# Causal attention, second attention over prediction errors, layer norms, routed experts

A Trainium2 kernel in Tile, and a series of changes to it. Each change is traced through the code, then its result is given.

The code fixes T at 512 and C at 256, so NB and NG are 4; `step(n)` runs once per group of four heads, with n = 4b + g, and some times more after the last group, and interleaves stages of neighbouring groups. In step n, `maxima` serves group n, `augment` group n - 1, `scores` groups n - 2 and n - 3, and `normalize` group n - 3, while the output projection, the norms and the experts of sequence 0 follow further behind. TensorE runs in the order of the code into four PSUM tiles of two banks each; for the most part ScalarE takes the exponentials and copies, VectorE the maxima and normalizations, GpSimd the masks and sums, and DMAs spread the projected rows. The running maxima enter the score matmul as extra rows of `qm` against rows of -1 in `kk`. The tiles `q_t`, `kk_t`, `mx`, `v_pad` and `e_pad` are allocated once and reused by index, so the framework orders their reads and writes as the code states them, while tagged tiles wait for a free slot.

## The inputs

The reference program's inputs, by name, type and shape:

~~~text
L0_attn_x: float32 [32, 512, 256]
L0_attn_W_attn: float32 [256, 512]
L0_attn_b_attn: float32 [512]
L0_attn_W_k2: float32 [256, 256]
L0_attn_b_k2: float32 [256]
L0_attn_W_proj: float32 [256, 256]
L0_attn_b_proj: float32 [256]
L0_ffn_router_indices: int32 [512, 2]
L0_ffn_routing_weights: float32 [512, 8]
L0_ffn_gate_up_proj: float32 [8, 256, 512]
L0_ffn_gate_up_proj_bias: float32 [8, 512]
L0_ffn_down_proj: float32 [8, 256, 256]
L0_ffn_down_proj_bias: float32 [8, 256]
~~~

## The kernel

This version passes the check below.

~~~python
from contextlib import ExitStack
import concourse.bass as bass
import concourse.tile as tile
from concourse import mybir
from concourse.masks import make_identity
from concourse._compat import with_exitstack
F32 = mybir.dt.float32
BF16 = mybir.dt.bfloat16
I32 = mybir.dt.int32
AF = mybir.ActivationFunctionType
ALU = mybir.AluOpType
AX = mybir.AxisListType
P = 128
HD = 16
HS = 32
GH = 4
NH2 = 2
EPS = 1e-5
NEG = -3.0e38
ALPHA = 1.702
LIMIT = 7.0
@with_exitstack
def block_kernel(
    ctx: ExitStack,
    tc: tile.TileContext,
    x: bass.AP,
    xT: bass.AP,
    w_qkk2: bass.AP,
    b_qkk2: bass.AP,
    w_proj: bass.AP,
    b_proj: bass.AP,
    idx: bass.AP,
    rw: bass.AP,
    w_gu: bass.AP,
    b_gu: bass.AP,
    w_dn: bass.AP,
    b_dn: bass.AP,
    out: bass.AP,
):
    nc = tc.nc
    B, T, C = x.shape
    NB = T // P
    NC = C // P
    NG = C // (GH * HD)
    E = w_gu.shape[0]
    NF = w_gu.shape[3] // P
    M = idx.shape[0]
    assert M == T, "the experts' tokens are those of the first sequence"
    ctx.enter_context(tc.manual_schedule(engines={mybir.EngineType.PE}))
    const = ctx.enter_context(tc.tile_pool(name="const", bufs=1))
    seq = ctx.enter_context(tc.tile_pool(name="seq", bufs=2))
    grp = ctx.enter_context(tc.tile_pool(name="grp", bufs=3))
    work = ctx.enter_context(tc.tile_pool(name="work", bufs=2))
    small = ctx.enter_context(tc.tile_pool(name="small", bufs=4))
    psum = ctx.enter_context(tc.tile_pool(name="psum", bufs=4, space=bass.MemoryType.PSUM))
    def bank2(name):
        return psum.tile([P, 2, T], F32, tag="ps", name=name)
    wq_sb = const.tile([P, 3, NC, C], F32, name="wq_sb")
    for m in range(3):
        for c in range(NC):
            nc.sync.dma_start(
                wq_sb[:, m, c].rearrange("p (h d) -> p h d", d=HD),
                w_qkk2[m, c * P : (c + 1) * P].rearrange("p (h s) -> p h s", s=HS)[:, :, 0:HD],
            )
    bq_sb = const.tile([P, 3, NG], F32, name="bq_sb")
    nc.sync.dma_start(bq_sb, b_qkk2)
    bp_qk = const.tile([P, 3, NG // 2], F32, name="bp_qk")
    for h in range(2 * GH):
        nc.sync.dma_start(
            bp_qk[HD * h : HD * (h + 1)],
            b_qkk2[HS * (h % GH) : HS * (h % GH) + HD, :, h // GH :: 2],
        )
    q_t = [const.tile([P, T], F32, name=f"q_t{i}") for i in range(4)]
    kk_t = [const.tile([P, 2, T], F32, name=f"kk_t{i}") for i in range(6)]
    wp_sb = const.tile([P, NC, C], F32, name="wp_sb")
    nc.scalar.dma_start(wp_sb, w_proj.rearrange("(c p) f -> p c f", p=P))
    bp_sb = const.tile([P, C], F32, name="bp_sb")
    nc.scalar.dma_start(bp_sb, b_proj.broadcast_to([P, C]))
    bp2 = const.tile([P, C], F32, name="bp2")
    nc.vector.tensor_add(bp2, bp_sb, bp_sb)
    ident = const.tile([P, P], F32, name="ident")
    make_identity(nc, ident)
    mhalf = const.tile([P, NB], F32, name="mhalf")
    nc.gpsimd.memset(mhalf, -0.5)
    pick = const.tile([P, NB, P], BF16, name="pick")
    hide = const.tile([P, NB, 4, P], BF16, name="hide")
    nc.gpsimd.memset(pick, 0.0)
    nc.gpsimd.memset(hide, 0.0)
    for r in range(GH):
        rows = slice(HS * r, HS * (r + 1))
        for c in range(NB):
            nc.gpsimd.affine_select(
                pick[rows, c], pick[rows, c], pattern=[[-1, P]], compare_op=ALU.not_equal, fill=1.0,
                base=HS * c, channel_multiplier=1,
            )
            for k in range(4):
                nc.gpsimd.affine_select(
                    hide[rows, c, k], hide[rows, c, k], pattern=[[-1, P]], compare_op=ALU.is_ge, fill=NEG,
                    base=HS * c - k // 2, channel_multiplier=1,
                )
        nc.gpsimd.memset(hide[HS * r : HS * r + 1, 0, 3, 0:1], 0.0)
    v_pad = const.tile([P, NB, NG * GH, HS], F32, name="v_pad")
    e_pad = const.tile([P, NB, NG * GH, HS], F32, name="e_pad")
    for t in (v_pad, e_pad):
        nc.gpsimd.memset(t, 1.0)
    mx = [const.tile([P, NB, GH, HS], F32, name=f"mx{i}") for i in range(2)]
    for t in mx:
        nc.vector.memset(t, 0.0)
    zero = mx[0].rearrange("p n h s -> p (n h s)")
    for t in q_t:
        nc.scalar.activation(t, zero, AF.Identity, bias=bq_sb[:, 0, 0:1])
    for t in kk_t:
        for m in range(2):
            nc.scalar.activation(t[:, m], zero, AF.Identity, bias=bq_sb[:, 1 + m, 0:1])
    seqs = {}
    groups = {}
    def load(b):
        s = seqs[b] = {}
        s["xT"] = seq.tile([P, NC, T], F32, tag="xT", name=f"xT{b}")
        nc.sync.dma_start(s["xT"], xT[b].rearrange("(c p) t -> p c t", p=P))
        s["x"] = seq.tile([P, NB, C], F32, tag="x", name=f"x{b}")
        nc.sync.dma_start(s["x"], x[b].rearrange("(n p) c -> p n c", p=P))
    def load_next(b):
        s = seqs[b]
        s["xs"] = seq.tile([P, NB, C], F32, tag="xs", name=f"xs{b}")
        nc.sync.dma_start(s["xs"][:, 0 : NB - 1], x[b, 1 : T - P + 1].rearrange("(n p) c -> p n c", p=P))
        nc.sync.dma_start(s["xs"][0 : P - 1, NB - 1], x[b, T - P + 1 : T])
        nc.sync.dma_start(s["xs"][P - 1 : P, NB - 1], x[b, T - 1 : T])
    def prepare(n):
        b, g = divmod(n, NG)
        s = seqs[b]
        heads = slice(g * GH, (g + 1) * GH)
        nc.gpsimd.tensor_copy(
            v_pad[:, :, heads, 0:HD], s["x"].rearrange("p n (h d) -> p n h d", d=HD)[:, :, heads]
        )
    def project(two, m):
        b, half = divmod(two, NG // 2)
        ps = bank2(f"pj{two}_{m}")
        for c in range(NC):
            nc.tensor.matmul(
                ps[:, 0], wq_sb[:, m, c, half * P : (half + 1) * P], seqs[b]["xT"][:, c], start=(c == 0), stop=(c == NC - 1)
            )
        pk = work.tile([P, T], F32, tag=f"half{(two + m) % 2}", name=f"pk{two}_{m}", bufs=1)
        nc.scalar.activation(pk, ps[:, 0], AF.Identity, bias=bp_qk[:, m, half : half + 1])
        for k in range(2):
            n = 2 * two + k
            d = groups.setdefault(n, {})
            if m == 0:
                t = d["q"] = q_t[n % len(q_t)]
            else:
                d["kk"] = kk_t[n % len(kk_t)]
                t = d["kk"][:, m - 1]
            for h in range(GH):
                r = (GH * k + h) * HD
                nc.sync.dma_start(t[HS * h : HS * h + HD], pk[r : r + HD])
    units = [
        ([(3, 0, 1, 0)], 3, 1, (0, 1)),
        ([(2, 0, 1, 0), (0, 0, 1, 3)], 2, 1, (0, 2)),
        ([(1, 0, 2, 0)], 1, 2, (1, 3)),
        ([(3, 1, 1, 0)], 3, 1, (2, 3)),
        ([(2, 1, 1, 0), (0, 1, 1, 3)], 2, 1, (2, 4)),
    ]
    def maxima(n, u, pair):
        d = groups[n]
        parts, first, step, kinds = units[u]
        ps = bank2(f"sm{n}_{u}_{pair}")
        blocks = ps.rearrange("p h (k c) -> p h k c", c=P)
        heads = [(hh, slice(HS * (NH2 * pair + hh), HS * (NH2 * pair + hh + 1))) for hh in range(NH2)]
        for c in range(NB):
            for hh, rows in heads:
                nc.tensor.matmul(
                    blocks[:, hh, first::step, HS * c :],
                    pick[rows, c],
                    hide[rows, c, kinds[0] : kinds[1], HS * c :],
                    start=(c == 0),
                    stop=False,
                )
        for i, a, na, at in parts:
            nk = (i + 1) * P
            view = ps[:, :, at * P : at * P + na * nk].rearrange("p h (a k) -> p h a k", k=nk)
            order = [slice(i * P, nk), slice(0, i * P)] if i else [slice(0, P)]
            for keys in order:
                for hh, rows in heads:
                    nc.tensor.matmul(
                        view[:, hh, :, keys],
                        d["q"][rows, i * P : (i + 1) * P],
                        d["kk"][rows, a : a + na, keys],
                        start=False,
                        stop=(at == parts[-1][3] and keys == order[-1]),
                    )
        for i, a, na, at in parts:
            nk = (i + 1) * P
            view = ps[:, :, at * P : at * P + na * nk].rearrange("p h (a k) -> p h a k", k=nk)
            to = mx[n % 2][:, i, NH2 * pair : NH2 * (pair + 1), HD + a : HD + a + na]
            nc.vector.tensor_reduce(to, view, AX.X, ALU.max)
    def augment(n):
        d = groups[n]
        ps = bank2(f"mt{n}")
        for i in range(NB):
            nc.tensor.transpose(
                ps[:, 0, i * P : (i + 1) * P], mx[n % 2][:, i].rearrange("p h s -> p (h s)"), ident
            )
        d["qm"] = grp.tile([P, T], F32, tag="qm", name=f"qm{n}")
        nc.vector.tensor_add(d["qm"], ps[:, 0], d["q"])
    banks = [
        [(0, 2, 0), (1, 2, 2)],
        [(1, 0, 0)],
        [(1, 1, 0), (1, 3, 3)],
        [(0, 0, 0)],
        [(0, 1, 0), (0, 3, 3)],
    ]
    def scores(n, u, pair):
        parts = [p for p in banks[u] if 0 <= n - p[0] < n_all]
        if not parts:
            return
        ps = bank2(f"sc{n}_{u}_{pair}")
        pt = work.tile([P, NH2, T], F32, tag=f"pt{u}", name=f"pt{n}_{u}_{pair}")
        for a, j, at in parts:
            d = groups[n - a]
            nq = T - j * P
            d["pt", a, j, pair] = pt[:, :, at * P : at * P + nq]
            for hh in range(NH2):
                rows = slice(HS * (NH2 * pair + hh), HS * (NH2 * pair + hh + 1))
                nc.tensor.matmul(
                    ps[:, hh, at * P : at * P + nq],
                    d["kk"][rows, a, j * P : (j + 1) * P],
                    d["qm"][rows, j * P :],
                    start=True,
                    stop=True,
                )
        lo = parts[0][2] * P
        hi = parts[-1][2] * P + T - parts[-1][1] * P
        nc.scalar.activation(pt[:, :, lo:hi], ps[:, :, lo:hi], AF.Exp, scale=HD**-0.5)
        for a, j, at in parts:
            diag = pt[:, :, at * P : (at + 1) * P]
            nc.gpsimd.affine_select(
                diag, diag, pattern=[[0, NH2], [1, P]], compare_op=ALU.is_ge, fill=0.0, base=-a, channel_multiplier=-1
            )
    def values(n, a):
        b, g = divmod(n, NG)
        d = groups[n]
        vals = (v_pad, e_pad)[a]
        ps = bank2(f"av{n}_{a}")
        for j in range(NB):
            for h in range(GH):
                nc.tensor.matmul(
                    ps[HS * h : HS * (h + 1), 0, j * P :],
                    vals[:, j, g * GH + h, :],
                    d["pt", a, j, h // NH2][:, h % NH2],
                    start=(j == 0),
                    stop=(j == NB - 1),
                )
        avs = d["avs", a] = work.tile([P, T], F32, tag="avs", name=f"avs{n}_{a}")
        nc.scalar.copy(avs, ps[:, 0])
    def normalize(n, a):
        b, g = divmod(n, NG)
        d, s = groups[n], seqs[b]
        ps = bank2(f"yt{n}_{a}")
        for i in range(NB):
            nc.tensor.transpose(ps[:, 0, i * P : (i + 1) * P], d["avs", a][:, i * P : (i + 1) * P], ident)
        got = ps[:, 0].rearrange("p (n h s) -> p n h s", h=GH, s=HS)
        den = small.tile([P, NB, GH], F32, tag="den", name=f"den{n}_{a}")
        nc.vector.tensor_scalar_max(den, got[:, :, :, HD], 1e-30)
        rden = small.tile([P, NB, GH], F32, tag="rden", name=f"rden{n}_{a}")
        nc.vector.reciprocal(rden, den)
        rb = rden.unsqueeze(3).to_broadcast([P, NB, GH, HD])
        cols = slice(g * GH * HD, (g + 1) * GH * HD)
        def heads(t):
            return t[:, :, cols].rearrange("p n (h d) -> p n h d", d=HD)
        if a == 0:
            if g == 0:
                s["y"] = seq.tile([P, NB, C], F32, tag="y", name=f"y{b}")
            nc.vector.tensor_mul(heads(s["y"]), got[:, :, :, 0:HD], rb)
            nc.gpsimd.tensor_sub(e_pad[:, :, g * GH : (g + 1) * GH, 0:HD], heads(s["xs"]), heads(s["y"]))
        else:
            y2 = work.tile([P, NB, GH * HD], F32, tag="y2", name=f"y2_{n}")
            nc.vector.tensor_mul(y2.rearrange("p n (h d) -> p n h d", d=HD), got[:, :, :, 0:HD], rb)
            nc.gpsimd.tensor_add(s["y"][:, :, cols], s["y"][:, :, cols], y2)
            groups.pop(n)
    def norm(t, name):
        mv = small.tile([P, NB, 2], F32, tag="mv", name=f"mv{name}")
        for i in range(NB):
            stats = small.tile([P, nc.vector.BN_STATS_DIM], F32, tag="stats", name=f"st{name}_{i}")
            nc.vector.bn_stats(stats, t[:, i])
            nc.vector.bn_aggr(mv[:, i], stats)
        rstd = small.tile([P, NB], F32, tag="rstd", name=f"rs{name}")
        nc.gpsimd.tensor_scalar_add(rstd, mv[:, :, 1], EPS)
        nc.gpsimd.tensor_tensor(rstd, rstd, mhalf, ALU.pow)
        for i in range(NB):
            nc.vector.tensor_scalar(t[:, i], t[:, i], mv[:, i, 0:1], rstd[:, i : i + 1], ALU.subtract, ALU.mult)
    def second_norm(b, t):
        norm(t, f"b{b}")
        nc.sync.dma_start(out[b].rearrange("(n p) c -> p n c", p=P), t)
    def turn(b):
        s = seqs[b]
        s["xr"] = seq.tile([P, NB, C], F32, tag="xr", name=f"xr{b}", bufs=1)
        nc.sync.dma_start(s["xr"], x[b].rearrange("(n p) c -> p n c", p=P))
        nc.gpsimd.tensor_add(s["xr"], s["xr"], bp2.unsqueeze(1).to_broadcast([P, NB, C]))
        ysT = s["ysT"] = work.tile([P, NC, T], F32, tag="ysT", name=f"ysT{b}", bufs=1)
        ps = bank2(f"ys{b}")
        for c in range(NC):
            for i in range(NB):
                nc.tensor.transpose(ps[:, c, i * P : (i + 1) * P], s["y"][:, i, c * P : (c + 1) * P], ident)
        nc.scalar.copy(ysT, ps)
    def attended(b, half):
        s = seqs[b]
        if half == 0:
            pool = seq if b else const
            s["h"] = pool.tile([P, NB, C], F32, tag="h" if b else "h0", name=f"h{b}")
        ps = bank2(f"po{b}_{half}")
        two = slice(2 * half, 2 * half + 2)
        for i in range(2):
            for c in range(NC):
                nc.tensor.matmul(
                    ps[:, 0, i * C : (i + 1) * C],
                    s["ysT"][:, c, (2 * half + i) * P : (2 * half + i + 1) * P],
                    wp_sb[:, c],
                    start=(c == 0),
                    stop=(c == NC - 1),
                )
        nc.vector.tensor_add(
            s["h"][:, two], ps[:, 0].rearrange("p (i c) -> p i c", c=C), s["xr"][:, two]
        )
        if b:
            twice_normed(b, half)
        elif half:
            norm(s["h"], f"a{b}")
    def twice_normed(b, half):
        t = seqs[b]["h"]
        mv = small.tile([P, 2, 2], F32, tag="mv2", name=f"mv{b}_{half}")
        for k in range(2):
            stats = small.tile([P, nc.vector.BN_STATS_DIM], F32, tag="stats", name=f"st{b}_{half}_{k}")
            nc.vector.bn_stats(stats, t[:, 2 * half + k])
            nc.vector.bn_aggr(mv[:, k], stats)
        r = small.tile([P, 2], F32, tag="r2", name=f"r{b}_{half}")
        nc.gpsimd.tensor_scalar(r, mv[:, :, 1], 1.0 + EPS, EPS * EPS, ALU.mult, ALU.add)
        nc.gpsimd.tensor_tensor(r, r, mhalf[:, 0:2], ALU.pow)
        for k in range(2):
            i = 2 * half + k
            nc.gpsimd.tensor_scalar(t[:, i], t[:, i], mv[:, k, 0:1], r[:, k : k + 1], ALU.subtract, ALU.mult)
        if half:
            nc.sync.dma_start(out[b].rearrange("(n p) c -> p n c", p=P), t)
            seqs.pop(b)
    moe = {}
    def route():
        ids = const.tile([P, NB, 2], I32, name="ids")
        nc.gpsimd.dma_start(ids, idx.rearrange("(n p) k -> p n k", p=P))
        idf = const.tile([P, NB, 2], F32, name="idf")
        nc.vector.tensor_copy(idf, ids)
        rws = const.tile([P, NB, E], F32, name="rws")
        nc.gpsimd.dma_start(rws, rw.rearrange("(n p) e -> p n e", p=P))
        num = const.tile([P, E], I32, name="num")
        nc.gpsimd.iota(num, pattern=[[1, E]], base=0, channel_multiplier=0)
        numf = const.tile([P, E], F32, name="numf")
        nc.vector.tensor_copy(numf, num)
        wt = moe["w"] = const.tile([P, NB, E], F32, name="wt")
        hit = const.tile([P, NB, E], F32, name="hit")
        for i in range(NB):
            nc.vector.tensor_scalar(hit[:, i], numf, idf[:, i, 0:1], None, ALU.is_equal)
            nc.vector.scalar_tensor_tensor(wt[:, i], numf, idf[:, i, 1:2], hit[:, i], ALU.is_equal, ALU.add)
        nc.vector.tensor_mul(wt, wt, rws)
        moe["b_gu"] = const.tile([P, E, 2, NF], F32, name="b_gu_sb")
        nc.gpsimd.dma_start(moe["b_gu"], b_gu)
        moe["ones"] = const.tile([1, P], F32, name="ones")
        nc.vector.memset(moe["ones"], 1.0)
        moe["acc"] = const.tile([P, NB, C], F32, name="acc")
    def turn_tokens():
        moe["xT"] = const.tile([P, NC, T], F32, name="x1T")
        ps = bank2("x1T_ps")
        for c in range(NC):
            for i in range(NB):
                nc.tensor.transpose(ps[:, c, i * P : (i + 1) * P], seqs[0]["h"][:, i, c * P : (c + 1) * P], ident)
        nc.vector.tensor_copy(moe["xT"], ps)
    def load_expert(e):
        gu = moe["gu", e] = seq.tile([P, NC, 2, NF * P], F32, tag="gu", name=f"gu{e}")
        nc.sync.dma_start(gu, w_gu[e].rearrange("(c p) k f -> p c k f", p=P))
        dn = moe["dn", e] = seq.tile([P, NF, C], F32, tag="dn", name=f"dn{e}", bufs=1)
        nc.sync.dma_start(dn, w_dn[e].rearrange("(f p) c -> p f c", p=P))
        bd = moe["b_dn", e] = seq.tile([1, C], F32, tag="bd", name=f"bd{e}")
        nc.sync.dma_start(bd, b_dn[:, e])
    def hidden(e, f):
        if f == 0:
            moe["h", e] = work.tile([P, NF, T], F32, tag="hid", name=f"hid{e}", bufs=1)
        ps = bank2(f"gu{e}_{f}")
        half = []
        for k in range(2):
            for c in range(NC):
                nc.tensor.matmul(
                    ps[:, k],
                    moe["gu", e][:, c, k, f * P : (f + 1) * P],
                    moe["xT"][:, c],
                    start=(c == 0),
                    stop=(c == NC - 1),
                )
        for k in range(2):
            t = work.tile([P, T], F32, tag=f"half{k}", name=f"hf{e}_{f}_{k}", bufs=1)
            nc.vector.tensor_scalar(t, ps[:, k], moe["b_gu"][:, e, k, f : f + 1], LIMIT, ALU.add, ALU.min)
            half.append(t)
        gate, up = half
        sig = work.tile([P, T], F32, tag="sig", name=f"sig{e}_{f}", bufs=1)
        nc.scalar.activation(sig, gate, AF.Sigmoid, scale=ALPHA)
        nc.gpsimd.tensor_mul(sig, sig, gate)
        nc.vector.tensor_scalar(up, up, -LIMIT, 1.0, ALU.max, ALU.add)
        nc.gpsimd.tensor_mul(moe["h", e][:, f], sig, up)
    def down(e):
        ps = bank2(f"dn{e}").rearrange("p b (i c) -> p (b i) c", c=C)
        for i in range(NB):
            nc.tensor.matmul(ps[:, i], moe["ones"], moe["b_dn", e], start=True, stop=False)
            for f in range(NF):
                nc.tensor.matmul(
                    ps[:, i], moe["h", e][:, f, i * P : (i + 1) * P], moe["dn", e][:, f], start=False, stop=(f == NF - 1)
                )
        for i in range(NB):
            nc.vector.scalar_tensor_tensor(
                moe["acc"][:, i],
                ps[:, i],
                moe["w"][:, i, e : e + 1],
                (moe["acc"] if e else seqs[0]["h"])[:, i],
                ALU.mult,
                ALU.add,
            )
    n_all = B * NG
    first_expert = 2 * NG + 2
    def step(n):
        ready = lambda k: 0 <= k < n_all
        rest = [[] for _ in units]
        b, r = divmod(n, NG)
        if r == 1 and b + 1 < B:
            load(b + 1)
        if r == 3 and b + 1 < B:
            load_next(b + 1)
        if ready(n):
            prepare(n)
        if ready(n - 1):
            rest[0].append(lambda: augment(n - 1))
        if ready(n - 3):
            rest[0].append(lambda: normalize(n - 3, 0))
            rest[3].append(lambda: values(n - 3, 1))
            rest[4].append(lambda: normalize(n - 3, 1))
        two = n // 2 + 1
        if ready(2 * two):
            for m, s in [(0, 4)] if n % 2 == 0 else [(1, 1), (2, 4)]:
                rest[s].append(lambda m=m: project(two, m))
        if ready(n - 2):
            rest[4].append(lambda: values(n - 2, 0))
        b, r = divmod(n - 4, NG)
        if r == NG - 1 and 0 <= b < B:
            rest[2].append(lambda: turn(b))
        b2, r2 = divmod(n - 5, NG)
        if r2 == NG - 1 and 0 <= b2 < B:
            rest[1].append(lambda: attended(b2, 0))
            rest[2].append(lambda: attended(b2, 1))
        e = n - first_expert
        if e == -1:
            rest[4] += [route, turn_tokens, lambda: load_expert(0)]
        if 0 <= e < E:
            if e + 1 < E:
                load_expert(e + 1)
            rest[1].append(lambda: hidden(e, 0))
            rest[2].append(lambda: hidden(e, 1))
            rest[4].append(lambda: down(e))
        if e == E:
            rest[4].append(lambda: second_norm(0, moe["acc"]))
        for s in range(len(units)):
            for pair in range(2):
                scores(n - 2, s, 1 - pair)
                if ready(n):
                    maxima(n, s, pair)
            for f in rest[s]:
                f()
    load(0)
    load_next(0)
    for m in range(3):
        project(0, m)
    for n in range(max(n_all + 5, first_expert + E + 1)):
        step(n)
def kernel(
    L0_attn_x,
    L0_attn_W_attn,
    L0_attn_b_attn,
    L0_attn_W_k2,
    L0_attn_b_k2,
    L0_attn_W_proj,
    L0_attn_b_proj,
    L0_ffn_router_indices,
    L0_ffn_routing_weights,
    L0_ffn_gate_up_proj,
    L0_ffn_gate_up_proj_bias,
    L0_ffn_down_proj,
    L0_ffn_down_proj_bias,
):
    import numpy as np
    import concourse.bacc as bacc
    from concourse.bass_utils import run_bass_kernel_spmd
    x = np.asarray(L0_attn_x)
    B, T, C = x.shape
    NH = C // HD
    def heads_apart(w):
        w = w.reshape(*w.shape[:-1], NH, HD)
        pad = np.zeros((*w.shape[:-1], HS - HD), w.dtype)
        w = np.concatenate([w, pad], axis=-1)
        return w.reshape(*w.shape[:-2], NH * HS)
    w_attn, w_k2 = np.asarray(L0_attn_W_attn), np.asarray(L0_attn_W_k2)
    b_attn, b_k2 = np.asarray(L0_attn_b_attn), np.asarray(L0_attn_b_k2)
    w_qkk2 = np.stack([heads_apart(w) for w in (w_attn[:, :C], w_attn[:, C:], w_k2)])
    b_qkk2 = np.stack([heads_apart(v) for v in (b_attn[:C], b_attn[C:], b_k2)])
    by_head = b_qkk2.reshape(3, NH, HS)
    by_head[1, :, HD] = -1.0
    by_head[2, :, HD + 1] = -1.0
    b_qkk2 = b_qkk2.reshape(3, -1, P).transpose(2, 0, 1)
    gu, gub = np.asarray(L0_ffn_gate_up_proj), np.asarray(L0_ffn_gate_up_proj_bias)
    E, I = gu.shape[0], gu.shape[2] // 2
    w_gu = gu.reshape(E, C, I, 2).transpose(0, 1, 3, 2)
    b_gu = gub.reshape(E, I // P, P, 2).transpose(2, 0, 3, 1)
    arrays = {
        "x": x,
        "xT": x.transpose(0, 2, 1),
        "w_qkk2": w_qkk2,
        "b_qkk2": b_qkk2,
        "w_proj": L0_attn_W_proj,
        "b_proj": np.asarray(L0_attn_b_proj).reshape(1, C),
        "idx": L0_ffn_router_indices,
        "rw": L0_ffn_routing_weights,
        "w_gu": w_gu,
        "b_gu": b_gu,
        "w_dn": L0_ffn_down_proj,
        "b_dn": np.asarray(L0_ffn_down_proj_bias).reshape(1, E, C),
    }
    arrays = {f"in_{k}": np.ascontiguousarray(v) for k, v in arrays.items()}
    nc = bacc.Bacc("TRN2", target_bir_lowering=False, num_devices=1)
    args = [
        nc.dram_tensor(k, a.shape, mybir.dt.from_np(a.dtype), kind="ExternalInput").ap() for k, a in arrays.items()
    ]
    out = nc.dram_tensor("out_0", (B, T, C), F32, kind="ExternalOutput").ap()
    with tile.TileContext(nc) as tc:
        block_kernel(tc, *args, out)
    r = run_bass_kernel_spmd(nc, [arrays], core_ids=[0])
    return r.results[0]["out_0"]
~~~

## The check

Each version is built for the chip and then run in the instruction-level simulator with its race detector on. The run must end, and the outputs must be finite and agree with the reference within bounds. A version can fail by a data race (a PSUM bank conflict among them), a semaphore race, a deadlock, NaN or inf, wrong values, a read of memory that it has not written, or a refusal by the build. The simulator fills memory that was never written with NaN and refuses most reads of bytes that still belong to an earlier tile. Tile gives a tile its slot at its first write; tiles of one tag take their slots in the order in which the code first writes them, while other ready work may be reordered; a deadlock over slots is found when the kernel is built.

## Change 1, to the kernel above

~~~diff
--- before.py
+++ after.py
@@ -166,7 +166,7 @@
         ps = bank2(f"sm{n}_{u}_{pair}")
         blocks = ps.rearrange("p h (k c) -> p h k c", c=P)
         heads = [(hh, slice(HS * (NH2 * pair + hh), HS * (NH2 * pair + hh + 1))) for hh in range(NH2)]
-        for c in range(NB):
+        for c in (0, *range(NB - 1, 0, -1)):
             for hh, rows in heads:
                 nc.tensor.matmul(
                     blocks[:, hh, first::step, HS * c :],
@@ -201,7 +201,8 @@
                 ps[:, 0, i * P : (i + 1) * P], mx[n % 2][:, i].rearrange("p h s -> p (h s)"), ident
             )
         d["qm"] = grp.tile([P, T], F32, tag="qm", name=f"qm{n}")
-        nc.vector.tensor_add(d["qm"], ps[:, 0], d["q"])
+        nc.scalar.copy(d["qm"], ps[:, 0])
+        nc.gpsimd.tensor_add(d["qm"], d["qm"], d["q"])
     banks = [
         [(0, 2, 0), (1, 2, 2)],
         [(1, 0, 0)],
@@ -241,14 +242,15 @@
         d = groups[n]
         vals = (v_pad, e_pad)[a]
         ps = bank2(f"av{n}_{a}")
-        for j in range(NB):
+        order = [0, 2, 1, 3] if a == 0 else [0, 1, 3, 2]
+        for j in order:
             for h in range(GH):
                 nc.tensor.matmul(
                     ps[HS * h : HS * (h + 1), 0, j * P :],
                     vals[:, j, g * GH + h, :],
                     d["pt", a, j, h // NH2][:, h % NH2],
-                    start=(j == 0),
-                    stop=(j == NB - 1),
+                    start=(j == order[0]),
+                    stop=(j == order[-1]),
                 )
         avs = d["avs", a] = work.tile([P, T], F32, tag="avs", name=f"avs{n}_{a}")
         nc.scalar.copy(avs, ps[:, 0])
@@ -259,10 +261,13 @@
         for i in range(NB):
             nc.tensor.transpose(ps[:, 0, i * P : (i + 1) * P], d["avs", a][:, i * P : (i + 1) * P], ident)
         got = ps[:, 0].rearrange("p (n h s) -> p n h s", h=GH, s=HS)
-        den = small.tile([P, NB, GH], F32, tag="den", name=f"den{n}_{a}")
-        nc.vector.tensor_scalar_max(den, got[:, :, :, HD], 1e-30)
         rden = small.tile([P, NB, GH], F32, tag="rden", name=f"rden{n}_{a}")
-        nc.vector.reciprocal(rden, den)
+        sums = got[:, :, :, HD]
+        if a:
+            den = small.tile([P, NB, GH], F32, tag="den", name=f"den{n}")
+            nc.vector.tensor_scalar_max(den, sums, 1e-30)
+            sums = den
+        nc.vector.reciprocal(rden, sums)
         rb = rden.unsqueeze(3).to_broadcast([P, NB, GH, HD])
         cols = slice(g * GH * HD, (g + 1) * GH * HD)
         def heads(t):
@@ -420,7 +425,7 @@
                 ALU.add,
             )
     n_all = B * NG
-    first_expert = 2 * NG + 2
+    first_expert = 2 * NG + 3
     def step(n):
         ready = lambda k: 0 <= k < n_all
         rest = [[] for _ in units]
@@ -432,14 +437,14 @@
         if ready(n):
             prepare(n)
         if ready(n - 1):
-            rest[0].append(lambda: augment(n - 1))
+            rest[3].append(lambda: augment(n - 1))
         if ready(n - 3):
             rest[0].append(lambda: normalize(n - 3, 0))
             rest[3].append(lambda: values(n - 3, 1))
             rest[4].append(lambda: normalize(n - 3, 1))
         two = n // 2 + 1
         if ready(2 * two):
-            for m, s in [(0, 4)] if n % 2 == 0 else [(1, 1), (2, 4)]:
+            for m, s in [(1, 2)] if n % 2 == 0 else [(0, 1), (2, 2)]:
                 rest[s].append(lambda m=m: project(two, m))
         if ready(n - 2):
             rest[4].append(lambda: values(n - 2, 0))
@@ -448,8 +453,10 @@
             rest[2].append(lambda: turn(b))
         b2, r2 = divmod(n - 5, NG)
         if r2 == NG - 1 and 0 <= b2 < B:
-            rest[1].append(lambda: attended(b2, 0))
-            rest[2].append(lambda: attended(b2, 1))
+            rest[2].append(lambda: attended(b2, 0))
+        b3, r3 = divmod(n - 6, NG)
+        if r3 == NG - 1 and 0 <= b3 < B:
+            rest[0].append(lambda: attended(b3, 1))
         e = n - first_expert
         if e == -1:
             rest[4] += [route, turn_tokens, lambda: load_expert(0)]
@@ -472,7 +479,7 @@
     load_next(0)
     for m in range(3):
         project(0, m)
-    for n in range(max(n_all + 5, first_expert + E + 1)):
+    for n in range(max(n_all + 6, first_expert + E + 1)):
         step(n)
 def kernel(
     L0_attn_x,
~~~

The change reorders matmuls in maxima and values, splits the qm sum over two engines, drops the clamp for a == 0, and moves augment, project, attended and first_expert in the schedule. Two things are to be checked: whether every q_t and kk_t tile is refilled by project only after its last reader, and whether sums is nonzero at every query when a == 0.

`project(two, m)` writes `q_t[n % 4]` for m == 0 and half m - 1 of `kk_t[n % 6]` otherwise. At odd n, `project(two, 0)` refills the q_t tiles of groups n - 3 and n - 2, whose last reader `augment` stood in steps n - 2 and n - 1. `project(two, 2)` refills half 1 of groups n - 5 and n - 4, last read by `scores` with a = 1 in those same two steps. At even n, `project(two, 1)` refills half 0 of groups n - 4 and n - 3, which `scores` reads with a = 0, also in steps n - 2 and n - 1. Every refill follows its last reader.

Column HD of `v_pad` holds 1.0, so `sums` adds up the weights in `pt`. For a == 0, `base=-a` keeps each query's own key, and `maxima` covers the same keys. The key with the maximum gives a weight near 1, and no weight is negative, so `sums` is positive.

Both reordered loops still start with block 0, which covers every column that the later blocks add to. The last `attended(b3, 1)` falls in step n_all + 5, inside the range.

Verdict: it passes the check.

Result: the version passed the check.

## Change 2, on top of change 1

~~~diff
--- before.py
+++ after.py
@@ -275,7 +275,7 @@
         if a == 0:
             if g == 0:
                 s["y"] = seq.tile([P, NB, C], F32, tag="y", name=f"y{b}")
-            nc.vector.tensor_mul(heads(s["y"]), got[:, :, :, 0:HD], rb)
+            nc.vector.tensor_tensor(heads(s["y"]), got[:, :, :, 0:HD], sums, ALU.divide)
             nc.gpsimd.tensor_sub(e_pad[:, :, g * GH : (g + 1) * GH, 0:HD], heads(s["xs"]), heads(s["y"]))
         else:
             y2 = work.tile([P, NB, GH * HD], F32, tag="y2", name=f"y2_{n}")
~~~

For a == 0, the change computes heads(s["y"]) in normalize by dividing got by sums instead of multiplying it by the broadcast reciprocal rb. Two things are to be checked: whether got[:, :, :, 0:HD] and sums are operands that one VectorE instruction may read together from PSUM, and whether the shape of sums matches the HD columns that it divides.

`ps` in `normalize` comes from `bank2`, so it lies in the PSUM pool, and `got` is a view of `ps[:, 0]`. The line `sums = got[:, :, :, HD]` is another view of the same tile, and only the branch `if a:` replaces it with `den` from SBUF. For a == 0 the divide therefore names two tensor inputs in PSUM. `sums` has 16 elements per partition, so it is no pointer scalar. The Trainium skill's page "PSUM — Partial Sum Buffer" allows a VectorE instruction one tensor input from PSUM; given two, the chip reads the second as zeros without an error. In the version it starts from, the second input was `rb`, a view of `rden` in SBUF.

`sums` has shape [128, 4, 4], while `got[:, :, :, 0:HD]` has [128, 4, 4, 16]. Nothing applies `unsqueeze(3)` and `to_broadcast` to it, so the extents disagree as well. That second fault is not reached, because `tensor_tensor` rejects the operands' memory first.

`ready(n - 3)` first holds at n = 3, so the build stops there, at `normalize(0, 0)` in `rest[0]`.

Verdict: the build refuses it.

Result: the version was refused by the build.

~~~text
AssertionError: tensor_tensor: in0 and in1 cannot both be in PSUM; an instruction reads at most one non-scalar input from PSUM (copy one to SBUF first)
  line 483, in block_kernel: step(n)
  line 477, in step: f()
  line 442, in <lambda>: rest[0].append(lambda: normalize(n - 3, 0))
  line 278, in normalize: nc.vector.tensor_tensor(heads(s["y"]), got[:, :, :, 0:HD], sums, ALU.divide)
~~~

## Change 3, to the kernel above

~~~diff
--- before.py
+++ after.py
@@ -241,14 +241,15 @@
         d = groups[n]
         vals = (v_pad, e_pad)[a]
         ps = bank2(f"av{n}_{a}")
-        for j in range(NB):
+        order = [0, 2, 1, 3] if a == 0 else [0, 1, 3, 2]
+        for j in order:
             for h in range(GH):
                 nc.tensor.matmul(
                     ps[HS * h : HS * (h + 1), 0, j * P :],
                     vals[:, j, g * GH + h, :],
                     d["pt", a, j, h // NH2][:, h % NH2],
-                    start=(j == 0),
-                    stop=(j == NB - 1),
+                    start=(j == order[0]),
+                    stop=(j == order[-1]),
                 )
         avs = d["avs", a] = work.tile([P, T], F32, tag="avs", name=f"avs{n}_{a}")
         nc.scalar.copy(avs, ps[:, 0])
~~~

The change makes values accumulate the key blocks j in the order 0, 2, 1, 3 for a == 0 and 0, 1, 3, 2 for a == 1, with start and stop following that order. Two things are to be checked: whether the start matmul covers every column of ps that later blocks add to, and whether scores has written each d["pt", a, j, pair] before values reads it.

Both orders begin with j = 0, whose matmul writes `ps[HS * h : HS * (h + 1), 0, j * P :]`, that is columns 0 to 511, with `start` set. Each h owns 32 partitions, one quadrant. By the Trainium skill's page "PSUM — Partial Sum Buffer", the first matmul of a group clears the written-bits of its bank in the quadrants it writes, so the four heads stay apart. Blocks 1, 2 and 3 then add to columns from 128, 256 and 384 onwards, all of them set by block 0. Both lists contain each j once, so only the order of the additions differs.

`values(n - 2, 0)` stands in `rest[4]`. Its blocks come from `banks`: j = 2 at u = 0, j = 0 at u = 3, j = 1 and 3 at u = 4, and both pairs of `scores` precede `rest[4]`. `values(n - 3, 1)` stands in `rest[3]`; its blocks come at u = 0, 1 and 2. The exponential and the `affine_select` on each `pt` also stand before these reads, and the framework makes the matmuls wait for them.

Verdict: it passes the check.

Result: the version passed the check.

## Change 4, on top of change 1

~~~diff
--- before.py
+++ after.py
@@ -425,7 +425,7 @@
                 ALU.add,
             )
     n_all = B * NG
-    first_expert = 2 * NG + 3
+    first_expert = 2 * NG + 2
     def step(n):
         ready = lambda k: 0 <= k < n_all
         rest = [[] for _ in units]
~~~

The change sets first_expert to 2 * NG + 2, so that route, turn_tokens and all the expert work begin one step earlier. Two things are to be checked: whether attended(0, 1) and its norm of seqs[0]["h"] come before turn_tokens in the code, and whether hidden and project can still share the slots of half0 and half1 without a deadlock.

With NG = 4, `first_expert` is 10, so `e == -1` holds in step 9, and `route` and `turn_tokens` enter its `rest[4]`. `attended(0, 0)` stands in `rest[2]` of step 8. For `attended(0, 1)`, `divmod(n - 6, NG)` gives (0, 3) at n = 9, in `rest[0]`, and its branch `elif half` calls `norm(s["h"], ...)`. `rest[0]` runs before `rest[4]`, so the transposes in `turn_tokens` read h after the norm has written it. `hidden(0, 0)` reads `moe["xT"]` only in step 10.

half0 and half1 have one slot each. In even steps `project(two, 1)` shares `rest[2]` with `hidden(e, 1)`; in odd steps `rest[1]` and `rest[2]` each hold a `project` followed by a `hidden`. Every call finishes its reads of `pk`, or of `gate` and `up`, before the next call's first write on those tags. These waits all point to earlier code.

The tag dn also has one slot, and `load_expert(e + 1)` is written before `down(e)`. That load waits for `down(e)`, which needs nothing from it. The DMAs of `project` on the same queue, which free half0 and half1 for `hidden(e, 0)` and `hidden(e, 1)`, are other ready work and may go ahead of that load, so no circle closes.

Verdict: it passes the check.

Result: the version passed the check.
